# A change to a kernel

A Trainium2 kernel in Tile. Each change is traced through the code before it is run; then its result is given, and at the end why.

## The inputs

From the reference program:

~~~python
kernel_name = 'mk_prb_d2_jaxref_r4_730af6'
~~~

The reference program's inputs, by name, type and shape:

~~~text
L0_attn_x: float32 [1, 4096, 256]
L0_attn_W_q: float32 [256, 256]
L0_attn_W_k: float32 [256, 256]
L0_attn_W_v: float32 [256, 256]
L0_attn_W_g: float32 [256, 256]
L0_attn_W_o: float32 [256, 256]
L0_attn_log_decay: float32 [256]
L0_ffn_expert_sel: float32 [16, 256]
L0_ffn_keys: float32 [16, 256, 128]
L0_ffn_values: float32 [16, 128, 256]
L1_attn_Wg: float32 [4, 256, 256]
L1_attn_bg: float32 [4, 256]
L1_attn_Wv: float32 [4, 256, 256]
L1_attn_bv: float32 [4, 256]
L1_attn_Wd: float32 [4, 256, 256]
L1_attn_bd: float32 [4, 256]
L1_attn_gate_W: float32 [256, 4]
L1_ffn_gate_w: float32 [8, 256]
L1_ffn_gate_b: float32 [8]
L1_ffn_expert_bias: float32 [8]
L1_ffn_w1: float32 [8, 256, 1024]
L1_ffn_b1: float32 [8, 1024]
L1_ffn_w2: float32 [8, 1024, 256]
L1_ffn_b2: float32 [8, 256]
~~~

## The kernel

This version passes the check below. Parts that the changes do not touch are left out, as marked.

~~~python
from contextlib import ExitStack
from itertools import cycle, repeat
import numpy as np
import concourse.bass as bass
import concourse.tile as tile
from concourse import mybir
from concourse._compat import with_exitstack
from concourse.masks import make_identity, make_upper_triangular
F32 = mybir.dt.float32
I32 = mybir.dt.int32
AF = mybir.ActivationFunctionType
ALU = mybir.AluOpType
AX = mybir.AxisListType
P = 128
T, D = 4096, 256
DC = D // P
CHUNK = 32
TB = 512
NB = T // TB
HB = TB // 2
NT = TB // P
NTT = T // P
E0, H0 = 16, 128
EG = 4
SG = 2
QC = 32
SEVEN = 7
M = 4
E1, FF = 8, 1024
FC = FF // P
SL = 256
SN = SL // P
# ... lines 33 to 35 left out
NS = NF + NU
# ... lines 37 to 43 left out
def tile_two_layers(
    ctx: ExitStack,
    tc: tile.TileContext,
    x: bass.AP,
    w_qkgvo: bass.AP,
    log_decay: bass.AP,
    e_sel: bass.AP,
    e_keys: bass.AP,
    e_vals: bass.AP,
    w_scan: bass.AP,
    b_scan: bass.AP,
    w_gate: bass.AP,
    gate_b: bass.AP,
    expert_bias: bass.AP,
    w1: bass.AP,
    b1: bass.AP,
    w2: bass.AP,
    b2: bass.AP,
    out: bass.AP,
):
    nc = tc.nc
    const = ctx.enter_context(tc.tile_pool(name="const", bufs=1, side="left"))
    dram = ctx.enter_context(tc.tile_pool(name="dram", bufs=1, space=bass.MemoryType.DRAM))
    res = ctx.enter_context(tc.tile_pool(name="res", bufs=1, side="left"))
    small = ctx.enter_context(tc.tile_pool(name="small", bufs=2, side="left"))
    ctx.enter_context(tc.manual_schedule(engines={PE, SP, ACT, DVE}))
    ident = const.tile([P, P], F32, name="ident")
    make_identity(nc, ident)
    before = const.tile([P, P], F32, name="before")
    make_upper_triangular(nc, before, val=1.0, diag=False)
    ones = const.tile([P, P], F32, name="ones")
# ... lines 75 to 81 stand in the diff
    load_x(0, NT)
    dec = const.tile([P, 1], F32, name="dec")
    step = const.tile([P, P], F32, name="step")
    mask = const.tile([P, P], F32, name="mask")
    def decay_mask():
        nc.scalar.activation(dec, dec, AF.Sigmoid)
        nc.vector.tensor_scalar(step, ones, dec, None, ALU.mult)
        nc.vector.memset(step.rearrange("p (g c) -> p g c", c=CHUNK)[:, :, 0:1], 0.0)
        nc.vector.tensor_tensor_scan(mask, step, ident, 0.0, ALU.mult, ALU.add)
    last = res.tile([P, M, DC], F32, name="last")
# ... lines 92 to 103 left out
    keep = const.tile([P, E1, NT], F32, name="keep")
    nc.vector.memset(keep, 1.0)
    nc.vector.memset(keep[:, :, 0:1], 0.0)
    pad = const.tile([P, D + 1], F32, name="pad")
    nc.gpsimd.memset(pad, 0.0)
    nc.gpsimd.memset(pad[:, D : D + 1].bitcast(I32), T)
    sel_d = [dram.tile([E0, TB], F32, name=f"sel_d_{b}") for b in range(NB)]
    comb_d = [dram.tile([M, TB], F32, name=f"comb_d_{b}") for b in range(NB)]
    xs_d = dram.tile([PADS + SL, D + 1], F32, name="xs_d")
    base_d = dram.tile([T + 1, D], F32, name="base_d")
    def inverse_root(y, var):
# ... lines 115 to 120 left out
        for _ in range(3):
# ... lines 122 to 124 left out
    def layernorm(xt, xn, mv, rstd):
# ... lines 126 to 130 left out
                yield
        inverse_root(rstd, mv[:, :, 1])
        yield
        for n in range(NT):
# ... lines 135 to 143 stand in the diff
            yield
    def first_max(wk, lg, nt, k, name):
        top = wk.tile([P, nt], F32, name=f"top_{name}")
        nc.vector.tensor_reduce(top, lg, AX.X, ALU.max)
        oh = wk.tile([P, nt, k], F32, name=f"oh_{name}")
        nc.vector.tensor_tensor(oh, lg, top.unsqueeze(2).broadcast_to([P, nt, k]), ALU.is_equal)
        nc.vector.tensor_tensor(oh, oh, rank[:, E1 - k :].unsqueeze(1).broadcast_to([P, nt, k]), ALU.mult)
        lead = wk.tile([P, nt], F32, name=f"lead_{name}")
        nc.vector.tensor_reduce(lead, oh, AX.X, ALU.max)
# ... lines 153 to 155 left out
    scan_only = ctx.enter_context(ExitStack())
    sums_only = ctx.enter_context(ExitStack())
    psc1 = ctx.enter_context(tc.tile_pool(name="ps_scan", bufs=1, space=bass.MemoryType.PSUM))
    xn1T = {}
    def blocks(pool, src, name, tag, eng, bufs=2):
        w = pool.tile([P, SG, SEVEN, P], F32, name=name, tag=tag, bufs=bufs)
        for k in range(2):
            for q in range(SG):
                eng.dma_start(out=w[:, q, 2 * k : 2 * k + 2, :], in_=src[k][:, q])
        return w
    def weight_sums(w, eng):
        a11, a12, a21, a22, s4, s2, s3 = (w[:, :, k, :] for k in range(SEVEN))
        eng.tensor_sub(s3, a11, a21)
        eng.tensor_add(a21, a21, a22)
        eng.tensor_sub(s2, a21, a11)
        eng.tensor_sub(s4, a12, s2)
    def column_sums(pool, xT, name, bufs):
        t = pool.tile([P, 4, HB], F32, name=name, tag="sums", bufs=bufs)
        b11, b12, b21, b22 = (xT[:, c, h * HB : (h + 1) * HB] for c in range(DC) for h in range(2))
        nc.gpsimd.tensor_sub(t[:, 0, :], b12, b11)
        nc.gpsimd.tensor_sub(t[:, 1, :], b22, t[:, 0, :])
# ... lines 177 to 183 stand in the diff
                nc.tensor.matmul(
                    to[:, q, :], w[:, q, at, :], cols[k - 1], start=start and q == 0, stop=True,
                    skip_group_check=True,
                )
        px, py = bank(f"px_{name}"), bank(f"py_{name}")
        product(1, px, True)
        product(2, py, True)
        u1 = keep(f"u1_{name}")
        nc.scalar.copy(u1, px)
# ... lines 193 to 212 stand in the diff
    UNITS = len(PAIRS) * CHUNKS
    wsum_d = [dram.tile([P, SG, SEVEN, P], F32, name=f"wsum_d_{s}") for s in range(len(PAIRS))]
    wraw_d = [dram.tile([P, SG, 4, P], F32, name=f"wraw_d_{s}") for s in range(len(PAIRS))]
    scan_w, cols1, pieces = {}, {}, []
    FIRST_PLAIN = (NB - 2) * len(PAIRS) + len(PAIRS) // 2
# ... lines 218 to 221 left out
    def scan_weights(i, pool=None):
        if i in scan_w or i >= NB * len(PAIRS):
            return
        s = i % len(PAIRS)
        if i >= FIRST_PLAIN:
            kw = {} if pool else {"tag": "wset", "bufs": 2}
            scan_w[i] = (pool or sk).tile([P, SG, 4, P], F32, name=f"wr_{i}", **kw)
            nc.sync.dma_start(out=scan_w[i], in_=wraw_d[s])
        else:
            scan_w[i] = sk.tile([P, SG, SEVEN, P], F32, name=f"ws_{i}", tag="wset", bufs=2)
            nc.sync.dma_start(out=scan_w[i], in_=wsum_d[s])
    def scan_sums():
        with tc.tile_pool(name="stage", bufs=1, side="left") as stage:
            w, lag = [], 3
            for s in range(len(PAIRS) + lag):
                if s < len(PAIRS):
                    w.append(blocks(stage, pair(s), f"wst_{s}", f"wst_{s}", nc.sync, 1))
# ... lines 239 to 242 left out
    def raw_weights(s):
        for k, half in enumerate(pair(s)):
            for q in range(SG):
                nc.sync.dma_start(out=wraw_d[s][:, q, 2 * k : 2 * k + 2, :], in_=half[:, q])
    def activate(z, src, s, ec, lo, hi):
        for q, (i, m) in enumerate(PAIRS[s]):
# ... lines 249 to 262 stand in the diff
                    )
                nc.scalar.activation(
                    z[ec][:, q, :], p, AF.Tanh if k == 1 else AF.Sigmoid, bias=bs[:, k, m, ec : ec + 1]
                )
                yield
    def scans(b):
        acc = sk.tile([P, DC, TB], F32, name=f"acc1_{b}", tag="acc1", bufs=2)
        sums[b] = acc
# ... lines 271 to 275 left out
        def scan(z, a, m, ec):
# ... lines 277 to 279 left out
            if b + 1 < NB:
                nc.gpsimd.tensor_copy(state, h[:, TB - 1 : TB])
        def weigh(z, m, ec):
            w, h = z[ec][:, 0, :], z[ec][:, 1, :]
            if m == 0:
                nc.vector.tensor_mul(acc[:, ec, :], h, cb[m])
            else:
                nc.vector.tensor_mul(w, h, cb[m])
                nc.vector.tensor_add(acc[:, ec, :], acc[:, ec, :], w)
        def follow(z, s):
# ... lines 290 to 295 left out
            for ec in range(DC):
                pieces.append(lambda ec=ec: gate(z, ec, alone))
            for ec in range(DC):
                pieces.append(lambda ec=ec: scan(z, a, m, ec))
                pieces.append(lambda ec=ec: weigh(z, m, ec))
            if s + 1 == len(PAIRS):
                pieces.append(lambda: finished.append(scans_out(b)))
        cb = {}
        for s in range(len(PAIRS)):
            i = b * len(PAIRS) + s
            scan_weights(i)
            scan_weights(i + 1)
            is_decay = PAIRS[s][0][0] == 2
            z = [
                sk.tile([P, SG, TB], F32, name=f"z_{i}_{ec}", tag="za" if is_decay else "zg", bufs=4)
                for ec in range(DC)
            ]
            if is_decay:
                for _, m in PAIRS[s]:
                    cb[m] = sk.tile([P, TB], F32, name=f"cb_{b}_{m}", tag="cb", bufs=4)
                    nc.sync.dma_start(out=cb[m], in_=comb_d[b][m : m + 1, :].broadcast_to([P, TB]))
            if i >= FIRST_PLAIN:
                for _ in plain(i, z, b, s):
                    while late:
                        late.pop()()
                    yield
                follow(z, s)
# ... lines 323 to 330 stand in the diff
                    late.pop()()
                yield
                next(it)
                activate(z, z[0][:, :, :HB], s, 0, 0, HB)
                yield
                next(it)
                yield
                px = next(it)
                activate(z, px, s, 0, HB, TB)
                next(it)
                rest_of(it)
                if s + 1 == len(PAIRS):
                    cols1.pop(b)
                def end(z=z, s=s):
                    activate(z, z[1], s, 1, 0, TB)
                    follow(z, s)
                late.append(end)
                yield
            scan_w.pop(i)
    late = []
# ... lines 351 to 357 stand in the diff
            if k:
                yield
            pt = room(f"pt1_{b}_{k}")
            for i in range(2):
                for ec in range(DC):
                    n = 2 * k + i
                    nc.tensor.transpose(
                        pt[:, i, ec * P : (ec + 1) * P], acc[:, ec, n * P : (n + 1) * P], ident
                    )
            nc.vector.tensor_add(xs[b][:, 2 * k : 2 * k + 2, :], xs[b][:, 2 * k : 2 * k + 2, :], pt)
        nc.gpsimd.dma_start(out=base_d[b * TB : (b + 1) * TB, :].rearrange("(n p) d -> p n d", p=P), in_=xs[b])
        yield 0
# ... lines 370 to 377 stand in the diff
        nonlocal steps_done
        for _ in range(k):
            if finished and steps_done % CHUNKS == 2 and next(finished[0], 0) == 0:
                finished.pop(0)
            n = 2 if len(pieces) > 4 else 1
            due = pieces[:n]
            del pieces[:n]
            next(scan_steps)
            steps_done += 1
            for piece in due:
                piece()
    def rest_of(it):
        for _ in it:
            pass
    filled, written = [], []
    def apart(dma, others, reason):
        for other in others:
            tc.declare_no_dep(dma.ins, other.ins, reason=reason)
        others.append(dma)
    with ExitStack() as l0:
# ... lines 398 to 406 stand in the diff
            return w
        idle = psc1.tile([P, TB], F32, name="idle", tag="px")
        def busy(n):
# ... lines 410 to 412 left out
        wq, wkk = (load_w(i, wk, nc.scalar, tag="selb", bufs=3) for i in (0, 1))
        nc.scalar.dma_start(out=dec, in_=log_decay[0:1, 0:1].broadcast_to([P, 1]))
        es = wp.tile([P, DC, QC], F32, name="es")
        nc.gpsimd.memset(es, 0.0)
        nc.sync.dma_start(out=es[:, :, :E0], in_=e_sel)
        both = wp.tile([P, SG, SEVEN, P], F32, name="both")
        for ec in range(DC):
# ... lines 420 to 426 stand in the diff
                return
            if i < E0 // EG:
                group = e_keys[:, g * EG : (g + 1) * EG].rearrange("p (q i) c h -> p q i c h", i=2)
                keys[i] = blocks(wp, [group[:, :, k] for k in range(2)], f"keys_{i}", "keys", nc.sync)
                ksum_d.append(dram.tile([P, SG, SEVEN, H0], F32, name=f"ksum_d_{g}"))
                if i > 1:
                    first_sums(i)
            else:
                keys[i] = wp.tile([P, SG, SEVEN, H0], F32, name=f"keys_{i}", tag="keys", bufs=2)
                nc.sync.dma_start(out=keys[i], in_=ksum_d[g])
        def first_sums(i):
# ... lines 438 to 448 stand in the diff
        gate_w_sb = const.tile([P, DC, QC], F32, name="gate_w_sb")
        nc.gpsimd.memset(gate_w_sb, 0.0)
        nc.sync.dma_start(out=gate_w_sb[:, :, :NG], in_=w_gate)
# ... lines 452 to 454 left out
        def load_late():
            nc.gpsimd.dma_start(out=bs, in_=b_scan)
            for n in range(SN):
                nc.gpsimd.dma_start(out=xs_d[PADS + n * P : PADS + (n + 1) * P, :], in_=pad)
            nc.gpsimd.dma_start(out=base_d[T : T + 1, :], in_=pad[0:1, :D])
        def fold():
# ... lines 461 to 467 stand in the diff
                            pt[:, ec, c * P : (c + 1) * P], w[:, c, ec * P : (ec + 1) * P], ident
                        )
# ... lines 470 to 476 stand in the diff
                        pw[:, c, :], raw[0][:, ec, c * P : (c + 1) * P], raw[1][:, ec, :],
                        start=(ec == 0), stop=(ec == DC - 1),
                    )
            nc.scalar.copy(
                both[:, 0, :4, :].rearrange("p (e c) h -> p c e h", c=DC), pw.rearrange("p c (e h) -> p c e h", h=P)
# ... lines 482 to 485 left out
        def quarters(to, w, xT):
            for c in range(DC):
                for n in range(NT):
                    nc.tensor.matmul(
                        to[n * QC : (n + 1) * QC, :], w[:, c, :], xT[:, c, n * P : (n + 1) * P],
                        start=(c == 0), stop=(c == DC - 1), tile_position=(0, n * QC),
                    )
        def residual(b, xn):
# ... lines 494 to 500 stand in the diff
            for n in range(NT):
                nc.sync.dma_start(out=sel_d[b][:, n * P : (n + 1) * P], in_=sel[n * QC : n * QC + E0, :])
        def norm0(b, out):
            xn = wk.tile([P, NT, D], F32, name=f"xn_{b}", tag="xn")
            mv = small.tile([P, NT, 2], F32, name="mv")
            rstd = small.tile([P, NT], F32, name="rstd")
            out[b] = xnT = wk.tile([P, DC, TB], F32, name=f"xnT_{b}", tag="xnT", bufs=2)
            yield from layernorm(xs[b], xn, mv, rstd)
            yield
# ... lines 510 to 516 stand in the diff
                busy(6)
                nc.scalar.copy(xnT[:, 0, :], pt[0])
# ... lines 519 to 536 stand in the diff
            yT, gT = yg[:, :, 0, :], yg[:, :, 1, :]
            it = sevens(f"{b}_yg", both, cols, [yg[:, ec] for ec in range(DC)])
# ... lines 539 to 545 stand in the diff
                        start=(c == 0), stop=(c == DC - 1),
                    )
                if n % 2:
                    nc.scalar.copy(v[:, n - 1 : n + 1, :], pv[-1])
            pv = []
            next(it)
# ... lines 552 to 554 left out
            next(it)
            next(aside, None)
            nc.scalar.activation(gT[:, 0, :HB], gT[:, 0, :HB], AF.Sigmoid)
            values(2)
            next(it)
            values(3)
            px = next(it)
            nc.scalar.copy(yT[:, 0, HB:], px[:, 0, :])
            nc.scalar.activation(gT[:, 0, HB:], px[:, 1, :], AF.Sigmoid)
            rest_of(it)
# ... lines 565 to 571 stand in the diff
                        k = slice(n * P + q, n * P + q + CHUNK)
                        nc.tensor.matmul(
                            pst[q : q + CHUNK, n, :], xnT[:, c, k], yT[:, c, k],
                            start=(c == 0), stop=(c == DC - 1), tile_position=(0, q),
                        )
            sT = wk.tile([P, NT, P], F32, name=f"sT_{b}", tag="u1")
            spread = [P, NT, P // CHUNK, CHUNK]
            nc.vector.tensor_tensor(
                sT.rearrange("p n (g c) -> p n g c", c=CHUNK), pst.unsqueeze(2).broadcast_to(spread),
                mask.rearrange("p (g c) -> p g c", c=CHUNK).unsqueeze(1).broadcast_to(spread), ALU.mult,
            )
            yield
            for ec in range(DC):
                po = pacc.tile([P, TB], F32, name=f"po_{b}_{ec}", tag="acc")
# ... lines 586 to 592 left out
        def selection(b, g):
            sb = []
            for i in range(2):
                t = wk.tile([P, SG, TB], F32, name=f"selb_{b}_{g}_{i}", tag="selb", bufs=3)
                nc.sync.dma_start(
                    out=t,
                    in_=sel_d[b][g * EG : (g + 1) * EG, :]
                    .rearrange("(q i) t -> i q t", i=2)[i].partition_broadcast(P),
# ... lines 601 to 610 stand in the diff
                def selected(i, src, lo, hi):
# ... lines 612 to 618 stand in the diff
                next(it)
                yield
                next(it)
                selected(0, r[0][:, :, :HB], 0, HB)
                yield
                px = next(it)
                selected(0, px, HB, TB)
                next(it)
# ... lines 627 to 669 stand in the diff
            rstd = small.tile([P, NT], F32, name="rstd")
            yield from layernorm(xs[b], xn, mv, rstd)
# ... lines 672 to 682 stand in the diff
                nc.vector.tensor_copy(gl, pg)
# ... lines 684 to 690 stand in the diff
            for k in range(2):
                nc.vector.tensor_tensor(
                    lg[:, :, M:], lg[:, :, M:], gbias[:, k, :].unsqueeze(1).broadcast_to([P, NT, E1]), ALU.add
# ... lines 694 to 706 left out
            comb_v = comb.rearrange("p m n -> p n m")
            nc.vector.tensor_tensor(comb_v, oh1, den.unsqueeze(2).broadcast_to([P, NT, M]), ALU.mult)
            nc.vector.tensor_tensor(oh2, oh2, ex.unsqueeze(2).broadcast_to([P, NT, M]), ALU.mult)
# ... lines 710 to 716 stand in the diff
                nc.tensor.matmul(
                    pr[:, k].rearrange("p n e -> p (n e)"), w, oh.rearrange("p n e -> p (n e)"), start=True, stop=True
                )
            combT = small.tile([M * NT, P], F32, name="combT")
            nc.vector.tensor_copy(combT, pct[: M * NT, :P])
# ... lines 722 to 727 left out
            nc.vector.tensor_tensor_scan(
                upto.rearrange("p e n -> p (e n)"), keep.rearrange("p e n -> p (e n)"),
# ... lines 730 to 737 left out
            nc.vector.tensor_reduce(pos, row, AX.X, ALU.add)
# ... lines 739 to 741 left out
            for n in range(NT):
                to = nc.gpsimd.indirect_dma_start(
                    out=xs_d, out_offset=bass.IndirectOffsetOnAxis(ap=pos_i[:, n : n + 1], axis=0),
                    in_=xn[:, n, :], in_offset=None,
# ... lines 746 to 748 left out
        xnT, cols0 = {}, {}
        first = l0.enter_context(ExitStack())
        first.enter_context(tc.manual_schedule(engines={POOL}))
        rest_of(norm0(0, xnT))
        for i in range(2):
            first_sums(i)
        for b in range(NB):
            cols = cols0.pop(b)
            selb0 = selection(b, 0)
            back = norm1(b - 1) if b > 0 else iter(())
            att = attention0(b, xnT[b], cols, back)
# ... lines 760 to 797 stand in the diff
        scan_step(4)
        next(back)
        next(back)
        next(back)
        scan_step(2)
        next(back)
        scan_step(1)
        next(back)
        scan_step(1)
        next(back)
        scan_step(4)
        rest_of(back)
        scan_step(3)
    sums_only.close()
    table_only = ctx.enter_context(ExitStack())
    tb = table_only.enter_context(tc.tile_pool(name="table", bufs=1, side="left"))
    for i in range(NB * len(PAIRS) - 4, NB * len(PAIRS) - 1):
# ... lines 815 to 820 stand in the diff
    nc.vector.tensor_copy(run_i, run)
    def fill():
        for e in range(E1):
            r = nc.sync.value_load(run_i[0:1, e : e + 1], min_val=e * RG, max_val=e * RG + T)
            to = nc.sync.dma_start(out=xs_d[bass.ds(r, P), :], in_=pad)
# ... lines 826 to 833 left out
    above = tb.tile([P, E1, NC], F32, name="above")
# ... lines 835 to 838 left out
    nc.vector.tensor_reduce(could, above, AX.X, ALU.add)
    ends = tb.tile([P, 2, E1], F32, name="ends")
    nc.vector.tensor_tensor_scan(ends[:, 0, :], ones[:, :E1], could, 0.0, ALU.mult, ALU.add)
    slots = tb.tile([P, 2, E1], F32, name="slots")
# ... lines 843 to 851 left out
    scan_step(3)
    scan_weights(NB * len(PAIRS) - 1)
# ... lines 854 to 860 left out
    nc.vector.tensor_reduce(owner, past, AX.X, ALU.add)
# ... lines 862 to 865 left out
    scan_step(3)
# ... lines 867 to 873 left out
    part = tb.tile([P, NS, E1 - 1], F32, name="part")
    for k, lo, n in ((0, 0, NF), (1, NF, NU)):
        nc.vector.tensor_tensor(
            part[:, lo : lo + n, :], past[:, lo : lo + n, : E1 - 1],
            more[:, k, :].unsqueeze(1).broadcast_to([P, n, E1 - 1]), ALU.mult,
        )
    at = tb.tile([P, NS], F32, name="at")
    nc.vector.tensor_reduce(at, part, AX.X, ALU.add)
    nc.vector.scalar_tensor_tensor(at[:, :NF], count[:, :NF], float(SL), at[:, :NF], ALU.mult, ALU.add)
    nc.vector.scalar_tensor_tensor(at[:, NF:], count[:, :NU], float(P), at[:, NF:], ALU.mult, ALU.add)
# ... lines 884 to 893 left out
    def places(pool, **kinds):
        for name, (shape, n) in kinds.items():
            sets.setdefault(name, [])
            sets[name].append([pool.tile(shape, F32, name=f"{name}_{len(sets[name])}_{k}") for k in range(n)])
# ... lines 898 to 903 left out
    places(
        wk, w1p=([P, DC, FF], 3), w2p=([P, FC, D], 3), b1p=([P, FC], 3), b2p=([P, D], 3),
# ... lines 906 to 922 left out
        return bass.IndirectOffsetOnAxis(ap=xrp(j)[:, n, D : D + 1].bitcast(I32), axis=0)
# ... lines 924 to 927 left out
    def rows(j):
        sn = parts(j)
        xT = xTp(j)[:, :, : sn * P]
        px = ps.tile([P, DC, sn * P], F32, name=f"px_{j}", tag="ps")
# ... lines 932 to 941 left out
    def first(j, steps):
# ... lines 943 to 945 left out
        for f in range(FC):
            ph = ps.tile([P, sn * P], F32, name=f"ph_{j}_{f}", tag="ps")
# ... lines 948 to 958 left out
    FP = FC // 2
    wsums = {}
    def quarters1(j):
        w = w1p(j).rearrange("p c (q i h) -> p c q i h", q=FP, i=2)
        return [w[:, c, :, i, :] for i in range(2) for c in range(DC)]
    def first_weights(j):
        a11, a12, a21, a22 = quarters1(j)
        wsums[j] = tl.tile([P, 3, FP, P], F32, name=f"wsum1_{j}", tag="wsum1", bufs=2)
        s4, s2, s3 = (wsums[j][:, k] for k in range(3))
        nc.gpsimd.tensor_sub(s3, a11, a21)
        nc.gpsimd.tensor_add(a21, a21, a22)
        nc.gpsimd.tensor_sub(s2, a21, a11)
        nc.gpsimd.tensor_sub(s4, a12, s2)
    def first_sums7(j):
        a11, a12, s1, a22 = quarters1(j)
        s4, s2, s3 = (wsums[j][:, k] for k in range(3))
        b11, b12, b21, b22 = (xTp(j)[:, c, h * P : (h + 1) * P] for c in range(DC) for h in range(SN))
        t = tl.tile([P, 4, P], F32, name=f"tsum1_{j}", tag="tsum1", bufs=2)
        nc.vector.tensor_sub(t[:, 0, :], b12, b11)
        nc.vector.tensor_sub(t[:, 1, :], b22, t[:, 0, :])
        nc.vector.tensor_sub(t[:, 2, :], b22, b12)
        nc.vector.tensor_sub(t[:, 3, :], b21, t[:, 1, :])
        terms = {
            1: (a11, b11), 2: (a12, b21), 3: (s4, b22), 4: (a22, t[:, 3, :]), 5: (s1, t[:, 0, :]),
            6: (s2, t[:, 1, :]), 7: (s3, t[:, 2, :]),
        }
        def product(k, to, start):
            w, x = terms[k]
            for q in range(FP):
                nc.tensor.matmul(
                    to[:, q, :], w[:, q, :], x, start=start and q == 0, stop=True, skip_group_check=True
                )
        h = hidden(j).rearrange("p (q i) (k t) -> p q i k t", i=2, k=SN)
        bias = b1p(j).rearrange("p (q i) -> p i q", i=2).unsqueeze(3)
        def biased(k, i, src):
            u = tl.tile([P, FP, P], F32, name=f"ub{k}_{j}", tag=f"ub{k}")
            nc.vector.tensor_tensor(u, src, bias[:, i].broadcast_to([P, FP, P]), ALU.add)
# ... lines 996 to 998 left out
        px, py = (psc1.tile([P, FP, P], F32, name=f"p{k}1_{j}", tag=f"p{k}") for k in "xy")
        product(1, px, True)
        product(2, py, True)
        u1 = biased(1, 0, px)
        nc.vector.tensor_add(h[:, :, 0, 0, :], py, u1)
# ... lines 1004 to 1010 stand in the diff
        product(5, px, False)
        u4 = biased(4, 1, px)
        nc.vector.tensor_add(h[:, :, 1, 1, :], pv, u4)
        relu(1, 1)
        yield
        product(3, px, False)
        product(4, pv, False)
        nc.vector.tensor_add(h[:, :, 1, 0, :], pv, u2)
        relu(1, 0)
        nc.vector.tensor_tensor(h[:, :, 0, 1, :], px, bias[:, 0].broadcast_to([P, FP, P]), ALU.add)
        relu(0, 1)
        yield
    def second(j):
        w2s, b2s = w2p(j), b2p(j)
        sn = parts(j)
        y[j] = wk.tile([P, sn, D], F32, name=f"y_{j}", tag="y", bufs=3)
        for n in range(sn):
            py = ps.tile([P, D], F32, name=f"py_{j}_{n}", tag="ps")
            for f in range(FC):
                nc.tensor.matmul(
                    py, hT[j][:, f, n * P : (n + 1) * P], w2s[:, f, :], start=(f == 0), stop=(f == FC - 1)
# ... lines 1032 to 1034 left out
            nc.vector.tensor_add(y[j][:, n, :], py, b2s)
            yield
    def finish(j):
        sn = parts(j)
        out_rows = y.pop(j)
# ... lines 1040 to 1046 left out
    scan_step(NB * UNITS - steps_done - 3 * CHUNKS + 1)
    weights(0)
    next(ends_filled)
    scan_step(CHUNKS)
# ... lines 1051 to 1054 left out
    scan_step(2 * CHUNKS - 1)
    rest_of(scan_steps)
    while pieces:
        pieces.pop(0)()
    ctx.enter_context(tc.manual_schedule(engines={POOL}))
    rows(0)
    used = nc.values_load(used_i[0:1, 0:1], min_val=MU, max_val=NU)
    rest_of(first(0, 4))
    rows(1)
    for j in range(NF):
# ... lines 1065 to 1069 left out
        if j + 1 < PLAIN:
            ahead = first(j + 1, 4)
        elif j + 1 < NF:
            ahead = first_sums7(j + 1)
        else:
            ahead = first(j + 1, 2)
        back = second(j)
# ... lines 1077 to 1145 left out
def kernel(**inputs):
# ... lines 1147 to 1150 left out
    for name, a in _laid_out(inputs).items():
        a = np.ascontiguousarray(a)
        arrays[f"in_{name}_dram"] = a
        args.append(
            nc.dram_tensor(f"in_{name}_dram", a.shape, mybir.dt.from_np(a.dtype), kind="ExternalInput").ap()
        )
    args.append(nc.dram_tensor("out_dram", (T, D), F32, kind="ExternalOutput").ap())
# ... lines 1158 to 1161 left out
~~~

## The check

Each version is built for the chip and then run in the instruction-level simulator with its race detector on. The run must end, and the outputs must be finite and agree with the reference within bounds. A version can fail by a data race, a semaphore race, a deadlock, NaN or inf, wrong values, a read of memory that it has not written, or a refusal by the build. The simulator fills memory that was never written with NaN and refuses most reads of bytes that still belong to an earlier tile. Tile gives a tile its slot at its first write; tiles of one tag take their slots in the order in which the code first writes them, while other ready work may be reordered; a deadlock over slots is found when the kernel is built.

## Change 1, to the kernel above

~~~diff
--- before.py
+++ after.py
@@ -75,7 +75,7 @@
     nc.gpsimd.memset(ones, 1.0)
     xs = {}
     def load_x(b, parts=1):
-        xs[b] = res.tile([P, NT, D], F32, name=f"x_{b}", tag="x", bufs=5)
+        xs[b] = res.tile([P, NT, D], F32, name=f"x_{b}", tag="x", bufs=4)
         rows = x[b * TB : (b + 1) * TB, :].rearrange("(n p) d -> p n d", p=P)
         for n in range(0, NT, NT // parts):
             nc.sync.dma_start(out=xs[b][:, n : n + NT // parts, :], in_=rows[:, n : n + NT // parts, :])
@@ -135,9 +135,10 @@
             nc.vector.tensor_scalar(
                 xn[:, n, :D], xt[:, n, :], mv[:, n, 0:1], rstd[:, n : n + 1], ALU.subtract, ALU.mult
             )
-    def transposed(ps, banks, dst, src):
+    def transposed(banks, dst, src):
         for c in range(DC):
-            pt = ps.tile([P, TB], F32, name="pt", tag=next(banks))
+            pool, tag = next(banks)
+            pt = pool.tile([P, TB], F32, name="pt", tag=tag)
             for n in range(NT):
                 nc.tensor.transpose(pt[:, n * P : (n + 1) * P], src[:, n, c * P : (c + 1) * P], ident)
             nc.scalar.copy(dst[:, c, :], pt)
@@ -177,7 +178,7 @@
         nc.gpsimd.tensor_sub(t[:, 2, :], b22, b12)
         nc.gpsimd.tensor_sub(t[:, 3, :], b21, t[:, 1, :])
         return b11, b21, b22, t[:, 3, :], t[:, 0, :], t[:, 1, :], t[:, 2, :]
-    def seven(name, w, cols, z, bank, keep):
+    def seven(name, w, cols, z, bank, keep, close=False):
         def product(k, to, start):
             at = (0, 1, 4, 3, 2, 5, 6)[k - 1]
             for q in range(SG):
@@ -193,20 +194,19 @@
         nc.vector.tensor_add(z[0][:, :, :HB], py, u1)
         yield
         product(6, px, False)
-        pv = bank(f"pv_{name}")
-        product(7, pv, True)
         u2 = keep(f"u2_{name}")
         nc.scalar.copy(u2, px)
         yield
-        product(5, px, False)
+        for k in (7, 5) if close else (5, 7):
+            product(k, px if k == 5 else py, k == 7)
         u4 = keep(f"u4_{name}")
         nc.scalar.copy(u4, px)
-        nc.vector.tensor_add(z[1][:, :, HB:], pv, u4)
+        nc.vector.tensor_add(z[1][:, :, HB:], py, u4)
         yield
         product(3, px, False)
-        product(4, pv, False)
+        product(4, py, False)
         yield px
-        nc.vector.tensor_add(z[1][:, :, :HB], pv, u2)
+        nc.vector.tensor_add(z[1][:, :, :HB], py, u2)
         yield
     PAIRS = [p for m in range(0, M, 2) for p in (((2, m), (2, m + 1)), ((0, m), (1, m)), ((0, m + 1), (1, m + 1)))]
     CHUNKS = 4
@@ -249,14 +249,12 @@
             nc.scalar.activation(
                 z[ec][:, q, lo:hi], src[:, q, :], AF.Tanh if i == 1 else AF.Sigmoid, bias=bs[:, i, m, ec : ec + 1]
             )
-    banks = cycle(("px", "py", "pv"))
-    def bank_of(i, name):
-        return name if i % 2 or name == "pv" else {"px": "py", "py": "px"}[name]
     def plain(i, z, b, s):
         w = scan_w[i]
         for ec in range(DC):
             for q, (k, m) in enumerate(PAIRS[s]):
-                p = psc1.tile([P, TB], F32, name=f"p_{i}_{ec}_{q}", tag=next(banks))
+                pool, tag = next(banks)
+                p = pool.tile([P, TB], F32, name=f"p_{i}_{ec}_{q}", tag=tag)
                 for c in range(DC):
                     nc.tensor.matmul(
                         p, w[:, q, 2 * ec + c, :], xn1T[b][:, c, :], start=(c == 0), stop=(c == DC - 1)
@@ -323,8 +321,8 @@
             else:
                 it = seven(
                     f"s{i}", scan_w[i], cols1[b], z,
-                    lambda n, i=i: psc1.tile([P, SG, HB], F32, name=n, tag=bank_of(i, n[:2])),
-                    lambda n: su.tile([P, SG, HB], F32, name=n, tag="u", bufs=4),
+                    lambda n: psc1.tile([P, SG, HB], F32, name=n, tag=n[:2]),
+                    lambda n: su.tile([P, SG, HB], F32, name=n, tag="u", bufs=3),
                 )
                 next(it)
                 while late:
@@ -351,7 +349,7 @@
     finished = []
     sums = {}
     def room(name):
-        return psc1.tile([P, 2, D], F32, name=name, tag=bank_of(steps_done // CHUNKS, "py"))
+        return psc1.tile([P, 2, D], F32, name=name, tag="py")
     def scans_out(b):
         acc = sums.pop(b)
         for k in range(NT // 2):
@@ -370,8 +368,6 @@
     def all_scans():
         for b in range(NB):
             yield from scans(b)
-    HALF = (1, 2, 2, 1, 1, 2, 2, 1)
-    SCANS_AT = [(0,) * E0, (0,) * len(HALF) + HALF] + [HALF + HALF] * (NB - 2)
     scan_steps = all_scans()
     steps_done = 0
     def scan_step(k=1):
@@ -398,9 +394,9 @@
         wp = l0.enter_context(tc.tile_pool(name="w0", bufs=1, side="right"))
         wk = l0.enter_context(tc.tile_pool(name="work0", bufs=1, side="right"))
         ps = l0.enter_context(tc.tile_pool(name="ps0", bufs=1, space=bass.MemoryType.PSUM))
-        pacc = l0.enter_context(tc.tile_pool(name="pacc", bufs=2, space=bass.MemoryType.PSUM))
-        third = cycle(("b", "c", "a"))
-        spare = repeat("c")
+        pacc = l0.enter_context(tc.tile_pool(name="pacc", bufs=4, space=bass.MemoryType.PSUM))
+        third = repeat((pacc, "acc"))
+        spare = repeat((ps, "b"))
         def load_w(i, pool, eng, **kw):
             w = pool.tile([P, DC, D], F32, name=f"w5_{i}", **kw)
             eng.dma_start(out=w, in_=w_qkgvo[i])
@@ -420,7 +416,8 @@
             nc.sync.dma_start(out=both[:, 1, 2 * ec : 2 * ec + 2, :], in_=w_qkgvo[2][:, :, ec * P : (ec + 1) * P])
         wv, wo = (load_w(i, wp, nc.sync) for i in (3, 4))
         load_x(1)
-        keys, vals, ksum_d = {}, {}, []
+        keys, vals, ksum_d, vsum_d = {}, {}, [], []
+        NB_G = E0 // EG
         def key_sums(i):
             g = i % (E0 // EG)
             if i in keys or i >= NB * (E0 // EG):
@@ -438,11 +435,23 @@
             weight_sums(keys[i], nc.gpsimd if i else nc.vector)
             nc.gpsimd.dma_start(out=ksum_d[i], in_=keys[i])
         def values(i):
-            g = i % (E0 // EG)
-            if i in vals or i >= NB * (E0 // EG):
+            g = i % NB_G
+            if i in vals or i >= NB * NB_G:
                 return
-            vals[i] = wp.tile([P, EG, D], F32, name=f"vals_{i}", tag="vals", bufs=2)
-            nc.sync.dma_start(out=vals[i], in_=e_vals[:, g * EG : (g + 1) * EG])
+            vals[i] = v = wp.tile([P, SG, SEVEN, P], F32, name=f"vals_{i}", tag="vals", bufs=2)
+            if i < NB_G:
+                group = e_vals[:, g * EG : (g + 1) * EG].rearrange("p (q i) (k d) -> p q i k d", i=2, k=2)
+                for at, (k, h) in ((0, (0, 0)), (5, (0, 1)), (1, (1, 0)), (2, (1, 1))):
+                    nc.sync.dma_start(out=v[:, :, at, :], in_=group[:, :, k, h])
+                vsum_d.append(dram.tile([P, SG, SEVEN, P], F32, name=f"vsum_d_{g}"))
+            else:
+                nc.sync.dma_start(out=v, in_=vsum_d[g])
+        def value_sums(i):
+            b11, b21, b22, t1, t2, t3, t4 = (vals[i][:, :, k, :] for k in range(SEVEN))
+            nc.vector.tensor_sub(t1, t3, b11)
+            nc.vector.tensor_sub(t2, b22, t1)
+            nc.vector.tensor_sub(t3, b22, t3)
+            nc.vector.tensor_sub(t4, b21, t2)
         for i in range(2):
             key_sums(i)
             values(i)
@@ -461,7 +470,7 @@
             raw = []
             for j, w in enumerate((wq, wkk)):
                 r = wk.tile([P, DC, D], F32, name=f"raw_{j}", tag="rs", bufs=3)
-                pt = ps.tile([P, DC, D], F32, name=f"ptw_{j}", tag=next(third))
+                pt = pacc.tile([P, DC, D], F32, name=f"ptw_{j}", tag="acc")
                 for ec in range(DC):
                     for c in range(DC):
                         nc.tensor.transpose(
@@ -470,7 +479,7 @@
                 nc.scalar.copy(r, pt)
                 raw.append(r)
                 busy(6 * j)
-            pw = ps.tile([P, DC, D], F32, name="pw", tag=next(third))
+            pw = pacc.tile([P, DC, D], F32, name="pw", tag="acc")
             for c in range(DC):
                 for ec in range(DC):
                     nc.tensor.matmul(
@@ -494,7 +503,8 @@
             for n in range(NT):
                 nc.gpsimd.tensor_add(xs[b][:, n, :], xs[b][:, n, :], xn[:, n, :])
         def chosen(b, xnT, bank):
-            psel = ps.tile([P, P], F32, name=f"psel_{b}", tag=bank)
+            pool, tag = bank
+            psel = pool.tile([P, P], F32, name=f"psel_{b}", tag=tag)
             quarters(psel, es, xnT)
             sel = wk.tile([P, P], F32, name=f"sel_{b}", tag="sel", bufs=1)
             nc.scalar.activation(sel, psel, AF.Sigmoid)
@@ -510,7 +520,7 @@
             if b == 0:
                 fold()
                 decay_mask()
-                pt = [ps.tile([P, TB], F32, name=f"pt_{c}", tag=next(third)) for c in range(DC)]
+                pt = [pacc.tile([P, TB], F32, name=f"pt_{c}", tag="acc") for c in range(DC)]
                 for n in range(NT):
                     for c in range(DC):
                         nc.tensor.transpose(pt[c][:, n * P : (n + 1) * P], xn[:, n, c * P : (c + 1) * P], ident)
@@ -519,18 +529,18 @@
                 nc.vector.tensor_copy(xnT[:, 1, :], pt[1])
                 cols0[b] = column_sums(wk, xnT, f"sums_{b}", 1)
             else:
-                yield from transposed(ps, spare, xnT, xn)
+                yield from transposed(spare, xnT, xn)
             residual(b, xn)
             chosen(b, xnT, next(third if b == 0 else spare))
             yield
             if b:
                 cols0[b] = column_sums(wk, xnT, f"sums_{b}", 1)
             yield
-        def sevens(name, w, cols, z):
+        def sevens(name, w, cols, z, close=False):
             return seven(
                 name, w, cols, z,
-                lambda n: ps.tile([P, SG, HB], F32, name=n, tag={"px": "a", "py": "c", "pv": "b"}[n[:2]]),
-                lambda n: wk.tile([P, SG, HB], F32, name=n, tag=n[:2]),
+                lambda n: ps.tile([P, SG, HB], F32, name=n, tag={"px": "a", "py": "b"}[n[:2]]),
+                lambda n: wk.tile([P, SG, HB], F32, name=n, tag=n[:2]), close,
             )
         def attention0(b, xnT, cols, aside):
             yg = wk.tile([P, DC, SG, TB], F32, name=f"yg_{b}", tag="proj")
@@ -539,7 +549,7 @@
             v = wk.tile([P, NT, D], F32, name=f"v_{b}", tag="rs", bufs=3)
             def values(n):
                 if n % 2 == 0:
-                    pv.append(psc1.tile([P, 2, D], F32, name=f"pv_{b}_{n}", tag=("py", "pv")[n // 2]))
+                    pv.append(psc1.tile([P, 2, D], F32, name=f"pv_{b}_{n}", tag=("px", "py")[n // 2]))
                 for c in range(DC):
                     nc.tensor.matmul(
                         pv[-1][:, n % 2, :], xnT[:, c, n * P : (n + 1) * P], wv[:, c, :],
@@ -565,7 +575,7 @@
             nc.scalar.activation(gT[:, 1, :], gT[:, 1, :], AF.Sigmoid)
             next(aside, None)
             yield
-            pst = ps.tile([P, NT, CHUNK], F32, name=f"pst_{b}", tag="b")
+            pst = pacc.tile([P, NT, CHUNK], F32, name=f"pst_{b}", tag="acc")
             for n in range(NT):
                 for c in range(DC):
                     for q in range(0, P, CHUNK):
@@ -601,10 +611,14 @@
                 )
                 sb.append(t)
             return sb
-        NB_G = E0 // EG
-        def experts0(b, cols, selb0, att, beside):
+        ORDER = [
+            "u s u s p0 u u X x1 u s b0 u X x2 u s b1 u u X x3 u s u s p1 u u X x4 u".split(),
+            "u s u u X x1 u s b0 u X x2 u s b1 u s p0 u u X x3 u s u u X x4 u s u".split(),
+        ]
+        PARTS = (1, 2, 4, 5, 7, 6, 3)
+        def experts0(b, cols, selb0, att, beside, step):
             rs = {}
-            def scores(g):
+            def scores(g, close=False):
                 selb = selb0 if g == 0 else selection(b, g)
                 r = [wk.tile([P, SG, TB], F32, name=f"rs_{b}_{g}_{i}", tag="rs", bufs=3) for i in range(2)]
                 rs[g] = r
@@ -612,7 +626,7 @@
                     nc.vector.scalar_tensor_tensor(
                         r[i][:, :, lo:hi], src, 0.0, selb[i][:, :, lo:hi], ALU.max, ALU.mult
                     )
-                it = sevens(f"{b}_{g}", keys.pop(NB_G * b + g), cols, r)
+                it = sevens(f"{b}_{g}", keys.pop(NB_G * b + g), cols, r, close)
                 next(it)
                 key_sums(NB_G * b + g + 1)
                 yield
@@ -627,43 +641,78 @@
                 selected(1, r[1], 0, TB)
                 rest_of(it)
                 yield
-            def into(n, lhsT, rhs, first, stop):
-                nc.tensor.matmul(
-                    acc[n // 2][:, n % 2, :], lhsT, rhs, start=first and n % 2 == 0, stop=stop, skip_group_check=True
-                )
-            def gated(n):
-                for c in range(DC):
-                    into(n, og[:, c, n * P : (n + 1) * P], wo[:, c, :], c == 0, False)
-            ahead = scores(0)
+            def score_sums(g):
+                a11, a12, a21, a22 = (r[:, :, h * HB : (h + 1) * HB] for h in range(2) for r in rs[g])
+                t = wk.tile([P, 4, SG, HB], F32, name=f"rsum_{b}_{g}", tag="proj")
+                eng = nc.gpsimd if b else nc.vector
+                eng.tensor_add(t[:, 0], a21, a22)
+                eng.tensor_sub(t[:, 1], a11, a21)
+                eng.tensor_sub(t[:, 2], t[:, 0], a11)
+                eng.tensor_sub(t[:, 3], a12, t[:, 2])
+                return {1: a11, 2: a12, 4: a22, 5: t[:, 0], 7: t[:, 1], 6: t[:, 2], 3: t[:, 3]}
+            ahead = scores(0, True)
             next(ahead)
             next(att)
             next(ahead)
+            next(ahead)
             next(att)
-            next(ahead)
             og = next(att)
-            acc = [pacc.tile([P, 2, D], F32, name=f"acc_{b}_{h}", tag="acc") for h in range(NT // 2)]
+            acc = [pacc.tile([P, 2, D], F32, name=f"acc_{b}_{h}", tag="acc") for h in range(4)]
             next(ahead)
             for n in range(NT):
-                gated(n)
-            k = 0
-            for g in range(E0 // EG):
-                ahead = scores(g + 1) if g + 1 < E0 // EG else iter(())
-                r = rs.pop(g)
+                for c in range(DC):
+                    nc.tensor.matmul(
+                        acc[n // 2][:, n % 2, :], og[:, c, n * P : (n + 1) * P], wo[:, c, :],
+                        start=(n % 2 == 0 and c == 0), stop=False, skip_group_check=True,
+                    )
+            m16, m57 = (acc[h].rearrange("p k (g d) -> p k g d", g=2) for h in (2, 3))
+            sums = {
+                1: m16[:, 0], 6: m16[:, 1], 5: m57[:, 0], 7: m57[:, 1], 2: acc[0][:, :, :P], 3: acc[0][:, :, P:],
+                4: acc[1][:, :, :P],
+            }
+            VAL = {1: 0, 2: 1, 3: 2, 4: 6, 5: 3, 6: 4, 7: 5}
+            def unit(g, k, q, part, val):
+                for h in range(2):
+                    nc.tensor.matmul(
+                        sums[k][:, h], part[k][:, q, h * P : (h + 1) * P], val[:, q, VAL[k], :],
+                        start=(k in (1, 5) and g == 0 and q == 0 and h == 0), stop=(g == NB_G - 1 and q == SG - 1),
+                        skip_group_check=True,
+                    )
+            xb = xs[b]
+            for g in range(NB_G):
+                ahead = scores(g + 1) if g + 1 < NB_G else iter(())
                 values(NB_G * b + g + 1)
+                if b == 0:
+                    value_sums(g)
+                part = score_sums(g)
+                rs.pop(g)
                 val = vals.pop(NB_G * b + g)
-                for i in range(2):
-                    for q in range(SG):
+                units = iter([(k, q) for k in PARTS for q in range(SG)])
+                for what in ORDER[g % 2]:
+                    if what == "u":
+                        k, q = next(units)
+                        unit(g, k, q, part, val)
+                        if g == NB_G - 1 and (k, q) == (4, SG - 1):
+                            nc.vector.tensor_add(xb[:, 2:, :], xb[:, 2:, :], acc[1])
+                    elif what == "X":
                         next(ahead, None)
-                        for n in range(NT):
-                            into(
-                                n, r[i][:, q, n * P : (n + 1) * P], val[:, SG * q + i, :], False, k == E0 - 1
-                            )
-                        for step in beside.get(k, ()):
-                            step()
-                        k += 1
-            for h in range(NT // 2):
-                at = xs[b][:, 2 * h : 2 * h + 2, :]
-                nc.vector.tensor_add(at, at, acc[h])
+                    elif what == "s":
+                        step(g)
+                    else:
+                        for f in beside.get((g, what), ()):
+                            f()
+                if b == 0:
+                    nc.gpsimd.dma_start(out=vsum_d[g], in_=val)
+            c1, c2 = (wk.tile([P, 2, D], F32, name=f"c_{b}_{k}", tag=k) for k in ("u2", "u4"))
+            both16 = wk.tile([P, 2, P], F32, name=f"both16_{b}", tag="u1")
+            nc.scalar.copy(c1[:, :, :P], sums[1])
+            nc.vector.tensor_add(both16, sums[6], c1[:, :, :P])
+            nc.vector.tensor_add(c1[:, :, P:], sums[5], both16)
+            nc.vector.tensor_add(c2[:, :, :P], sums[7], both16)
+            nc.vector.tensor_add(c2[:, :, P:], sums[5], c2[:, :, :P])
+            nc.vector.tensor_add(xb[:, :2, :], xb[:, :2, :], acc[0])
+            nc.vector.tensor_add(xb[:, :2, :], xb[:, :2, :], c1)
+            nc.vector.tensor_add(xb[:, 2:, :], xb[:, 2:, :], c2)
         def norm1(b):
             xn = wk.tile([P, NT, D + 1], F32, name=f"xn1_{b}", tag="xn1")
             mv = small.tile([P, NT, 2], F32, name="mv")
@@ -672,11 +721,14 @@
             nc.gpsimd.tensor_copy(xn[:, :, D : D + 1].bitcast(I32), ids[:, b * NT : (b + 1) * NT].unsqueeze(2))
             yield
             xn1T[b] = sk.tile([P, DC, TB], F32, name=f"xn1T_{b}", tag="xn1T", bufs=2)
-            side = spare if b + 1 < NB else third
-            yield from transposed(ps, side, xn1T[b], xn)
+            side = third if b + 1 == NB else iter([(ps, "b"), (ps, "b"), (psc1, "py"), (ps, "b"), (psc1, "py")])
+            def bank(shape, name):
+                pool, tag = next(side)
+                return pool.tile(shape, F32, name=f"{name}_{b}", tag=tag)
+            yield from transposed(side, xn1T[b], xn)
             if b * len(PAIRS) < FIRST_PLAIN:
                 cols1[b] = column_sums(su, xn1T[b], f"sums1_{b}", 2)
-            pg = ps.tile([P, P], F32, name=f"pg_{b}", tag=next(side))
+            pg = bank([P, P], "pg")
             quarters(pg, gate_w_sb, xn1T[b])
             gl = small.tile([P, P], F32, name="gl")
             if b + 1 < NB:
@@ -684,7 +736,7 @@
             else:
                 nc.scalar.copy(gl, pg)
             yield
-            pl = ps.tile([P, NT, QC], F32, name=f"pl_{b}", tag=next(side))
+            pl = bank([P, NT, QC], "pl")
             nc.tensor.transpose(pl.rearrange("p n e -> p (n e)"), gl, ident)
             lg = small.tile([P, NT, NG], F32, name="lg")
             nc.vector.tensor_copy(lg, pl[:, :, :NG])
@@ -710,7 +762,7 @@
             nc.vector.tensor_add(comb_v, comb_v, oh2)
             _, oh = first_max(small, lg[:, :, M:], NT, E1, "e")
             yield
-            pct = ps.tile([P, P + 2 * NT * E1], F32, name=f"pct_{b}", tag=next(side))
+            pct = bank([P, P + 2 * NT * E1], "pct")
             nc.tensor.transpose(pct[: M * NT, :P], comb.rearrange("p m n -> p (m n)"), ident)
             pr = pct[:, P:].rearrange("p (k n e) -> p k n e", k=2, n=NT)
             for k, w in enumerate((before, ones)):
@@ -760,38 +812,41 @@
             next(att)
             if b == 0:
                 load_late()
-            beside = {e: [] for e in range(E0)}
-            if b + 2 < NB:
-                beside[8].append(lambda b=b: load_x(b + 2))
-            for e, k in enumerate(SCANS_AT[b]):
-                if k:
-                    beside[e].append(lambda k=k: scan_step(k))
+            beside = {}
+            def at(g, what, f):
+                beside.setdefault((g, what), []).append(f)
+            def step(g):
+                if b > 1 or (b == 1 and g >= NB_G // 2):
+                    scan_step()
+            if 0 < b < NB - 1:
+                at(0, "x1", lambda: load_x(b + 1))
             if b > 0:
-                for e in (0, 1, 2, 3, 4, 5, 6):
-                    beside[e].append(lambda: next(back))
+                for p in ((0, "b0"), (0, "b1"), (0, "p1"), (1, "b0"), (1, "x2"), (1, "b1"), (1, "p0")):
+                    at(*p, lambda: next(back))
             if b + 1 < NB:
                 ahead = norm0(b + 1, xnT)
-                for e in (5, 7, 8, 9, 10, 12, 13) if b else (3, 4, 5, 8, 9, 12, 13):
-                    beside[e].append(lambda: next(ahead))
+                for p in ((1, "x1") if b else (0, "x3"), (1, "x3") if b else (1, "x1"), (1, "x4"), (2, "b0"), (2, "b1"),
+                          (3, "b0"), (3, "x2")):
+                    at(*p, lambda: next(ahead))
             if b == 0:
                 kept = scan_sums()
-                for e in (1, 2, 3, 4, 5, 6, 7, 8, 14):
-                    beside[e].append(lambda: next(kept))
+                for p in [(g, f"x{k}") for g in range(2) for k in range(1, 5)] + [(3, "x3")]:
+                    at(*p, lambda: next(kept))
             if b == 1:
-                beside[0].append(lambda: scan_weights(0))
+                at(0, "x1", lambda: scan_weights(0))
             if 1 < b < NB - 1:
                 for s in ((3, 4), (5,), (0,), (1,), (2,))[b - 2]:
-                    beside[5].append(lambda s=s: raw_weights(s))
-            experts0(b, cols, selb0, att, beside)
+                    at(1, "x1", lambda s=s: raw_weights(s))
+            experts0(b, cols, selb0, att, beside, step)
             if b == 0:
                 first.close()
                 rest_of(kept)
                 sk = scan_only.enter_context(tc.tile_pool(name="scan", bufs=1, side="left"))
                 su = sums_only.enter_context(tc.tile_pool(name="scan_sums", bufs=1, side="left"))
-        l0_ps, between = ps, repeat("a")
+        l0_acc = pacc
         def room(name):
-            return l0_ps.tile([P, 2, D], F32, name=name, tag=next(between))
-        third = cycle("bc")
+            return l0_acc.tile([P, 2, D], F32, name=name, tag="acc")
+        banks = cycle([(psc1, "px"), (psc1, "py"), (ps, "a"), (ps, "b")])
         back = norm1(NB - 1)
         for _ in range(3):
             next(back)
@@ -815,6 +870,8 @@
         scan_weights(i, tb)
     wk = ctx.enter_context(tc.tile_pool(name="work1", bufs=1, side="right"))
     ps = ctx.enter_context(tc.tile_pool(name="ps1", bufs=5, space=bass.MemoryType.PSUM))
+    psc2 = ctx.enter_context(tc.tile_pool(name="ps_scan2", bufs=1, space=bass.MemoryType.PSUM))
+    banks = cycle([(psc1, "px"), (psc1, "py"), (psc2, "pv")])
     def room(name):
         return ps.tile([P, 2, D], F32, name=name, tag="ps")
     run_i = const.tile([P, E1], I32, name="run_i")
@@ -1004,7 +1061,7 @@
         relu(0, 0)
         yield
         product(6, px, False)
-        pv = psc1.tile([P, FP, P], F32, name=f"pv1_{j}", tag="pv")
+        pv = psc2.tile([P, FP, P], F32, name=f"pv1_{j}", tag="pv")
         product(7, pv, True)
         u2 = biased(2, 1, px)
         yield
~~~

### Trace

1. Hunks in order.
 - `load_x`: tag "x" goes from 5 slots to 4.
 - `transposed`: takes (pool, tag) pairs.
 - `seven`: gains `close`. The `pv` tile is gone, and products 7 and 4 go into `py`.
 - `plain` and `bank_of`: `banks` is defined later as pairs. Scan sevens use tags px and py of `psc1`, and tag "u" has 3 slots.
 - `room`: tag "py" of `psc1`.
 - `HALF` and `SCANS_AT`: removed.
 - Pools: `pacc` goes to 4 slots, `ps0` to tags a and b. `third` and `spare` become repeated pairs.
 - `values` and `value_sums`: seven-part value weights, kept in DRAM `vsum_d`.
 - `fold`, `chosen`, `norm0`, `pst`: moved to `pacc` or `ps` "b".
 - `attention0`: value banks are px and py.
 - `experts0`: a new seven-product sum with orders of "u", "s", "X", b and p marks.
 - `norm1`: banks come from a list of `ps` "b" and `psc1` "py", for the last block from `third`.
 - Main loop: `beside` is keyed by (g, mark).
 - Tail: `psc2` gives tag "pv", and `room` and `banks` are rebound.

2. PSUM space. Layer 0 before: px, py, pv (3), a, b, c (3), acc (2), which is 8. After: px, py (2), a, b (2), acc (4), again 8. The tail has `psc1` 2, `ps1` 5 and `psc2` 1, also 8. Each tile is at most 512 fp32, one bank. Space holds.

3. Algebra of `seven` with the merged bank. px runs p1, then p1+p6 (copied to u2), then +p5 (u4), then +p3. py holds p2, which `nc.vector.tensor_add(z[0][:, :, :HB], py, u1)` reads. Product 7 then starts afresh: `start=start and q == 0` clears the bank's bits on q=0, and q=1 overwrites where the bits are clear, as the Trainium skill's PSUM page describes. After that py = p7, and u4+py gives the same sum as before. Product 4 adds, and py+u2 matches the old result. Both orders of (7, 5) give k==7 the start flag. The values agree.

4. Lifetime of `py`. Before, its last access was the z[0] add, in the first segment of `seven`. Now one tile handle covers product 2 up to the last add from `py`, in segment 5. Its slot cannot go back between p2 and p7, although the bytes are dead there. Does anything ask for the same tag within that span?

5. Segments of `seven` by yield: #1 p1, p2, u1, z[0] add; #2 p6, u2; #3 p7 and p5, u4, add; #4 p3, p4; #5 the last add. `scans` spends four steps per unit: step 1 runs #1, step 2 runs #2, step 3 runs #3, step 4 runs #4 and #5. After two steps of a unit, `py` has been written and p7 has yet to be emitted.

6. `scan_step` says `if finished and steps_done % CHUNKS == 2 and next(finished[0], 0) == 0`, and this runs ahead of `next(scan_steps)`. At remainder 2, steps 1 and 2 of the current unit are done. `scans_out` then runs `pt = room(f"pt1_{b}_{k}")` and writes it with `nc.tensor.transpose`. `room` is now `psc1.tile(..., tag="py")`, with one slot.

7. Counts. Each ORDER row has 6 "s". `step` acts for b==1 with g of 2 or 3 (12 steps), then 24 steps per b. Units of block 0 end at step 24, in the middle of b=2. The end of its last pair is queued in `late`, is called in unit 6's first step, and puts pieces on the list; the last piece appends `scans_out(0)` to `finished`. A few steps later a remainder of 2 arrives, for example step 30 or 34, in unit 7 or 8. FIRST_PLAIN is 6*6+3 = 39, so those units use `seven` and hold `py`. At that point `room` is still the `psc1` version, since the rebinding comes after the b loop.

8. Consequence. The transposes into `pt1_0_0` need the "py" slot. The slot frees only after every accessor of `py_s7` (or `py_s8`), including p7 and p4. Those matmuls are emitted later on TensorE, which is in `manual_schedule(engines={PE, SP, ACT, DVE})`, so the transposes stand ahead of them. TensorE waits at the transpose for a slot that only its own later matmuls can free. In the earlier version the p7 bank was separate, so `py` was free at exactly this point.

9. The layer-0 sevens, tag "b" of `ps0`. `scores` runs #1 at the first "X", #2 at the second, #3 at the third. Marks b0 and b1 lie after the first and second "X", so `py` of "b" is held and p7 not yet issued. `norm0` for the next block is advanced at (2, "b0"), (2, "b1") and (3, "b0"), and its `transposed(spare, ...)` and `chosen` take `(ps, "b")`. Some `layernorm` lines are left out, so which call lands on which mark is not fully visible, yet these marks are inside the held span. The same cycle can therefore appear as early as b=0.

10. `norm1` places. `pg` and `pct` take `(psc1, "py")`. Marks p0 and p1 of row 0 follow 2 and 6 "s", and p0 of row 1 follows 6+4=10. All leave remainder 2, since b=2 starts at 12. The marks are thus placed on the assumption that `py` is free after two steps; the single handle in `seven` contradicts it.

11. `x` with 4 slots: `load_x(0)` and `load_x(1)` come early, and `load_x(b + 1)` follows at (0, "x1") for b of 1 to 6. Block b-4's store to `base_d` must finish before block b's load can start. At b=3, `load_x(4)` needs block 0's slot; block 0's `scans_out` finishes around steps 30 to 40, while b=3 begins at step 36, and "x1" of g=0 comes after 2 more steps. With first emission at 30 the second part comes at 34 and the final store follows that same call. If the first is at 34, the second is at 38, after that mark, and the load waits on SP for a later store. The left-out `follow` lines decide this count, so it stays open.

12. Value sums. `value_sums` reads indices 0, 5, 1, 2: the unpack gives b11=0, b21=1, b22=2, t1=3, t2=4, t3=5, t4=6. The DMAs fill 0, 5, 1 and 2, so t3 holds b12 first and each read has a writer. Indices 3, 4 and 6 are written before use. VAL maps 4 to 6 (t4), 5 to 3, 6 to 4, 7 to 5. Consistent.

13. Start flags in `unit`. Banks acc[2] and acc[3] start with k=1 and k=5 at g=0, q=0, h=0. Products 6 and 7 share those banks without start, and PARTS puts 1 before 6 and 5 before 7, so their bits are clear when they first write. acc[0] and acc[1] were started by the gated products. No lost partial sum is seen.

14. Weighing. Arithmetic and PSUM space hold. The deciding fault is the live range of `py` across product 7 while `room` (and the b and p borrowers) require its sole slot on the in-order TensorE stream. The printed lines fix it for `scans_out` on any schedule. The forecast is a slot deadlock, found when the kernel is built.

Verdict before the run: it deadlocks (chance of passing: 7 in 100).

### Result

The version deadlocked.

~~~text
DeadlockException: Deadlock detected!
Tile pt_785 (needed by I-786, InstMatmult from kernel.py::143) is waiting for a slot of tag 'b' of pool 'ps0' (bufs=1); all of that tag's slots are held by py_0_3_773.
Tile vals_4_835 (needed by I-836, InstDMACopy from kernel.py::448) is waiting for a slot of tag 'vals' of pool 'w0' (bufs=2); all of that tag's slots are held by vals_2_601, vals_3_743.
If the tiles on a line above must be live at the same time, raise bufs= for their tag or give some of them another tag.
  line 1215, in kernel: with tile.TileContext(nc) as tc:
~~~

## Trying a fix

Steps 4 and 9 found this fault: `pt_785`, the transpose I-786 from `transposed`, needs tag 'b' of `ps0` while `py_0_3_773` keeps it for product 7. `vals_4_835` then waits on `vals_2_601` and `vals_3_743`, whose units stand behind that transpose. Product 7 needs its own tile handle.

~~~diff
--- before.py
+++ after.py
@@ -198,4 +198,5 @@
         nc.scalar.copy(u2, px)
         yield
+        py = bank(f"py7_{name}")
         for k in (7, 5) if close else (5, 7):
             product(k, px if k == 5 else py, k == 7)
~~~

The first `py` is released after the z[0] add, so borrowers at b0, b1, p0, p1 and in `room` fit before product 7 starts a new tile of the same tag. Values and the 8 banks stay as they were. By the printed steps the scan borrowers fall at remainder 2. The remaining risk is a hidden wait, chiefly for tag "x" with 4 slots, where left-out `follow` lines matter, or for the "proj" and "acc" tiles. Chance of passing: 85 in 100.

The patched version passed the check.

The run confirms that product 7 in a fresh tile of the same tag clears the deadlock, and that the 4 slots of "x" and the "proj" and "acc" tiles hide no second one; the patched version was not run on a chip. The patch cures the fault. It sits in the shared `seven`, so it serves scans and layer 0, and it keeps the merged bank. Product 7 had to wait for the `z[0]` add anyway; where another tile borrows the slot, it now also waits for that tile's last access.

## Why change 1 failed

The rule comes from the message and the stated slot behaviour: on a one-slot tag, the first write of a second tile waits for every access of the first. Before the change, products 7 and 4 had `pv`, a tile of another tag, so the life of `py` ended at the `z[0]` add and a borrower could take its slot before product 7.

On a chip. The build stops while the instructions are being ordered, so no program exists and nothing reaches a chip.

The trace in hindsight. The forecast was right, with the true cause. Steps 4 and 5 decided it; step 9 named the very pool, tag, borrower and block of the message, though it rested partly on left-out `layernorm` lines, which the message settles.

Step 14 named the true fault, but put `room` first, as used by `scans_out`. That starts at b=2, while the reported cycle is already in block 0; no run reached the `scans_out` cycle. The patched version lacks it, since product 7 has a fresh tile there too.

Step 10 counts "Marks p0 and p1 of row 0" among the placed `norm1` marks: the list holds `(0, "p1")` but no `(0, "p0")`. Its counts 2, 6 and 10 are right. Step 9 also puts `(3, "b0")` inside the held span: at g=3 `ahead` is `iter(())` and `scores(3)` has ended with the fourth "X" of g=2, so no `py` of `scores` is live at that mark.

Step 11's doubt about 4 slots of "x" closes: the patched version keeps `bufs=4` and passes.

To carry over. When a change merges two tiles into one handle, list every other tile of that tag first written between the handle's first and last access. If no other slot of the tag can come free for such a tile, and a later access of the handle stands behind that tile's first write on an engine whose order `manual_schedule` fixes, the build deadlocks; dead bytes in between do not free the slot.
